# First layer-norm statistics: per-tile gram squares replaced, for groups 1 to 3, by a vector, scalar and tensor engine sum of squares spread over the second half of the kernel

A Trainium2 kernel in raw Bass, reviewed for correctness before it was run.

## The reference

~~~python
import numpy as np
import jax
import jax.numpy as jnp
def _softmax(x, axis=-1):
    return jax.nn.softmax(x, axis=axis)
def _gelu(x):
    return jax.nn.gelu(x, approximate=True)
def _silu(x):
    return jax.nn.silu(x)
def _sigmoid(x):
    return jax.nn.sigmoid(x)
def _layernorm(x, axis=-1, eps=1e-05):
    m = jnp.mean(x, axis=axis, keepdims=True)
    v = jnp.var(x, axis=axis, keepdims=True)
    return (x - m) / jnp.sqrt(v + eps)
def _scatter_add(tgt, idx, src, axis=0):
    return tgt.at[idx].add(src)
def _segment_sum(src, seg, n):
    return jax.ops.segment_sum(src, seg, n)
kernel_name = 'mk_seq_postln_d1_jaxref_r4_bc0ee2'
def setup_inputs(seed: int=0):
    np.random.seed(seed)
    _w = jnp.asarray
    def _L0_attn_setup():
        import math
        import jax, jax.numpy as jnp
        import numpy as np
        IN_F, OUT_F, HID = (1024, 1024, 1024)
        WINDOW, STRIPES = (6, 3)
        def make_sparse_mask(n_in=IN_F, n_out=OUT_F, window=WINDOW, stripes=STRIPES):
            m = np.zeros((n_in, n_out), dtype=np.float32)
            stride = int(math.sqrt(n_in))
            for k in range(stripes):
                ps = stride * k
                for i in range(0, n_in, window):
                    m[ps + i:ps + i + window, i:i + window] = 1.0
            mb = m.astype(bool)
            return jnp.asarray((mb | mb.T).astype(np.float32))
        key = jax.random.key(seed)
        k1, k2, k3, k4 = jax.random.split(key, 4)
        scale = 1.0 / math.sqrt(IN_F)
        x = jax.random.normal(k1, (8, 192, IN_F), dtype=jnp.float32)
        w1 = jax.random.normal(k2, (HID, IN_F), dtype=jnp.float32) * scale
        w2 = jax.random.normal(k3, (OUT_F, HID), dtype=jnp.float32) * scale
        b2 = jax.random.normal(k4, (OUT_F,), dtype=jnp.float32) * scale
        return {'x': x, 'w1': w1, 'w2': w2, 'b2': b2, 'sparse_mask': make_sparse_mask()}
    _L0_attn_in = _L0_attn_setup()
    def _L0_ffn_setup():
        import jax, jax.numpy as jnp
        import numpy as np
        B_L, B_H = (4, 8)
        LIN_SLOPE, LIN_INTER, EST_T = (1.0, 0.0, 64.0)
        BATCH, SEQ, IN_F, OUT_F = (4, 512, 1024, 1024)
        MAX_BITS = 8
        def dequant_kbit(qweight, lut, bit):
            O, I32 = (qweight.shape[1], qweight.shape[2])
            shifts = jnp.arange(32, dtype=jnp.int32)
            idx = jnp.zeros((O, I32 * 32), dtype=jnp.int32)
            for p in range(bit):
                bits = (qweight[p][:, :, None] >> shifts & 1).reshape(O, I32 * 32)
                idx = idx | bits << p
            return jnp.take_along_axis(lut, idx, axis=1)
        key = jax.random.key(seed)
        k = jax.random.split(key, 5)
        x = jax.random.normal(k[0], (BATCH, SEQ, IN_F), dtype=jnp.float32)
        qweight = jax.random.randint(k[1], (MAX_BITS, OUT_F, IN_F // 32), 0, 2147483647, dtype=jnp.int32)
        lut4 = jax.random.normal(k[2], (OUT_F, 2 ** B_L), dtype=jnp.float32) * 0.02
        lut8 = jax.random.normal(k[3], (OUT_F, 2 ** B_H), dtype=jnp.float32) * 0.02
        bias = jax.random.normal(k[4], (OUT_F,), dtype=jnp.float32) * 0.01
        return {'x': x, 'qweight': qweight, 'lut4': lut4, 'lut8': lut8, 'bias': bias}
    _L0_ffn_in = _L0_ffn_setup()
    _d = {'L0_attn_x': _L0_attn_in['x'], 'L0_attn_w1': _L0_attn_in['w1'], 'L0_attn_w2': _L0_attn_in['w2'], 'L0_attn_b2': _L0_attn_in['b2'], 'L0_attn_sparse_mask': _L0_attn_in['sparse_mask'], 'L0_ffn_qweight': _L0_ffn_in['qweight'], 'L0_ffn_lut4': _L0_ffn_in['lut4'], 'L0_ffn_lut8': _L0_ffn_in['lut8'], 'L0_ffn_bias': _L0_ffn_in['bias']}
    _x0 = _d['L0_attn_x']
    _d['L0_attn_x'] = jax.random.normal(jax.random.fold_in(jax.random.key(seed), 1), (4, 512, 1024), dtype=_x0.dtype)
    del _x0
    return _d
def reference(L0_attn_x, L0_attn_w1, L0_attn_w2, L0_attn_b2, L0_attn_sparse_mask, L0_ffn_qweight, L0_ffn_lut4, L0_ffn_lut8, L0_ffn_bias):
    def _L0_attn_ref(x, w1, w2, b2, sparse_mask):
        import math
        import jax, jax.numpy as jnp
        import numpy as np
        IN_F, OUT_F, HID = (1024, 1024, 1024)
        WINDOW, STRIPES = (6, 3)
        def make_sparse_mask(n_in=IN_F, n_out=OUT_F, window=WINDOW, stripes=STRIPES):
            m = np.zeros((n_in, n_out), dtype=np.float32)
            stride = int(math.sqrt(n_in))
            for k in range(stripes):
                ps = stride * k
                for i in range(0, n_in, window):
                    m[ps + i:ps + i + window, i:i + window] = 1.0
            mb = m.astype(bool)
            return jnp.asarray((mb | mb.T).astype(np.float32))
        attn = jnp.einsum('ds,td->st', w1, w2) * sparse_mask
        y = jnp.einsum('bds,st->bdt', x, attn) + b2
        return jax.nn.gelu(y, approximate=False)
    def _L0_ffn_ref(x, qweight, lut4, lut8, bias):
        import jax, jax.numpy as jnp
        import numpy as np
        B_L, B_H = (4, 8)
        LIN_SLOPE, LIN_INTER, EST_T = (1.0, 0.0, 64.0)
        BATCH, SEQ, IN_F, OUT_F = (4, 512, 1024, 1024)
        MAX_BITS = 8
        def dequant_kbit(qweight, lut, bit):
            O, I32 = (qweight.shape[1], qweight.shape[2])
            shifts = jnp.arange(32, dtype=jnp.int32)
            idx = jnp.zeros((O, I32 * 32), dtype=jnp.int32)
            for p in range(bit):
                bits = (qweight[p][:, :, None] >> shifts & 1).reshape(O, I32 * 32)
                idx = idx | bits << p
            return jnp.take_along_axis(lut, idx, axis=1)
        e = jnp.linalg.norm(x, axis=-1) * LIN_SLOPE + LIN_INTER
        mask = e > EST_T
        w_l = dequant_kbit(qweight, lut4, B_L)
        w_h = dequant_kbit(qweight, lut8, B_H)
        y_l = jnp.einsum('bsi,oi->bso', x, w_l)
        y_h = jnp.einsum('bsi,oi->bso', x, w_h)
        y = jnp.where(mask[..., None], y_h, y_l) + bias
        return y
    x = L0_attn_x
    x = _layernorm(x + _L0_attn_ref(x, L0_attn_w1, L0_attn_w2, L0_attn_b2, L0_attn_sparse_mask), axis=-1)
    x = _layernorm(x + _L0_ffn_ref(x, L0_ffn_qweight, L0_ffn_lut4, L0_ffn_lut8, L0_ffn_bias), axis=-1)
    return x
_drawn_inputs = setup_inputs
def setup_inputs(seed=0):
    import zlib
    import numpy as np
    out = dict(_drawn_inputs(seed))
    spreads = {}
    factors = {'L0_attn_b2': 3.691, 'L0_ffn_bias': 6.77}
    for name, (base, spread) in spreads.items():
        noise = np.random.default_rng([zlib.crc32(name.encode()), seed]).standard_normal(out[name].shape)
        drawn = base * np.exp(spread * noise) if base else spread * noise
        out[name] = jnp.asarray(drawn.astype(out[name].dtype))
    for name, factor in factors.items():
        out[name] = (out[name] * factor).astype(out[name].dtype)
    return out
~~~

## The kernel before

This version passed the check below.

Parts that the change does not touch are left out, as marked.

~~~python
import numpy as np
from contextlib import ExitStack
import concourse.bass as bass
from concourse import mybir
P = 128
EPS = 1e-5
EST_T = 64.0
LIN_SLOPE, LIN_INTER = 1.0, 0.0
GROUP = 512
WINDOW, STRIDE, STRIPES = 6, 32, 3
SIDE = P // 2
SPAN = STRIDE * (STRIPES - 1)
BITS = 8
REACH = -(-(SPAN + WINDOW - 1) // BITS) * BITS
EDGE = 4
def excess_rows(d):
    found = []
    for u in range(d // P):
        low = max(0, WINDOW * ((P * u - SPAN) // WINDOW))
        high = min(d, WINDOW * ((P * (u + 1) - 1) // WINDOW + 1) + SPAN)
        found += [(u, 0, r) for r in range(low, P * u - SIDE)]
        found += [(u, 1, r) for r in range(P * (u + 1) + SIDE, high)]
# ... lines 23 to 27 left out
def post_ln_block(nc, xt, xr, xe_in, w1d, w1e, w2d, w2e, b2c, mask, mask_b, mask_e, mask_rest, qbits, lut4, lut8, bias, out):
    f32, f32r, bf16 = mybir.dt.float32, mybir.dt.float32r, mybir.dt.bfloat16
    i32, u16, u8 = mybir.dt.int32, mybir.dt.uint16, mybir.dt.uint8
    ALU, ACT, AXIS = mybir.AluOpType, mybir.ActivationFunctionType, mybir.AxisListType
    GROUPS, KB = xt.shape[0], xt.shape[1]
    D = KB * P
    TILES = GROUPS * GROUP // P
    PER_GROUP = GROUP // P
    HALF = D // 2
    PAIRS = KB // 2
    LOW_BITS, HIGH_BITS = 4, 8
    WORDS = D // 32
    LEAVES = 8
    MERGES = 7
    BYTES = D // BITS
    LOW_BIT_OF_EACH = 0x0101
    STRIP = REACH + P + REACH
    BLOCKS = 2 * KB - 1
    FRONT = KB // 2
    ROW_PIECES = ((0, 1), (1, 2), (2, 4), (4, 6), (6, 8))
    Q_PIECES = ((0, 2), (2, 4), (4, 8))
    UNITS = sorted({u for u, _, _ in excess_rows(D)})
    E_ROWS = P // 8
    assert all(len(rows) <= E_ROWS for rows in excess_order(D))
    REST = mask_rest.shape[2]
    WARM_UP = 9
    HALF_BLOCKS = KB // 2
    QUARTER = D // 4
    WIDE = QUARTER + 2
    EARLY_PARTS = 2 * TILES
    STATS_AHEAD = 2
    LAST_PAIR = KB - 2
    LAST = TILES - 1
    LATE = (LAST_PAIR, LAST_PAIR + 1)
    X_ON_ACT = (1, 3)
    DECODE = LEAVES + 3
    EARLY_STEPS = [11, 1, 1, 1, 1, 2, 0, 0]
    MIX_STEPS = [(3, 3), (2, 1), (2, 1), (2, 0)]
    MIX_Z = {2: ((0, 0), (0, 1)), 3: ((0, 2), (0, 3))}
    FIRST_Z = [((1, 0), (1, 1)), ((1, 2),), ((1, 3),)] + [((2 + n // PAIRS, n % PAIRS),) for n in range(2 * PAIRS)] + [()] * 5
    FIRST_STEPS = [2, 2, 2, 1, 2, 2, 2, 1, 2, 2, 2, 2, 3, 2, 3, 2]
    SECOND_STEPS = [2] * 15 + [3]
    BESIDE = (0, 2, 1, 3, 5, 4, 6)
    HALVES = 2 * len(BESIDE)
    FIRST_TURN_GROUP = 0
    TURN_IN_FIRST = {6: 2, 12: 3}
    TURN_IN_SECOND = {1: 4, 6: 5, 11: 6}
    BAND_FIRST = FRONT
    def table_steps(bits):
        return 2 + 2 * bits + 2 * 2 ** bits
    ctx = ExitStack()
    with ctx:
        def sem(name):
            return ctx.enter_context(nc.semaphore(name))
        base = ctx.enter_context(nc.sbuf_tensor("arena", [P, 212 * 1024 - 4352], mybir.dt.uint8))
        origin = 16512
        KIB = 1024
        def at(name, kib, shape, dt):
            return nc.alloc_sbuf_tensor_at(name, [P] + shape, dt, offset=origin + int(kib * KIB))
        z = at("z", 0, [GROUPS, KB, GROUP], f32)
# ... lines 88 to 99 left out
        warm = at("warm", 140, [HALF], bf16)
        mix_hi = at("mix_hi", 144.25, [BLOCKS, P], f32r)
        mix_lo = at("mix_lo", 151.75, [BLOCKS, P], f32r)
        mix_raw = at("mix_raw", 151.75, [BLOCKS, P], f32)
        mix_e = at("mix_e", 159.25, [len(UNITS), P], f32r)
        xe = at("xe", 162.25, [2, GROUP], f32r)
        xe_raw = at("xe_raw", 166.25, [GROUP], f32)
        lin = at("lin", 128, [2, 2, KB, WIDE], f32r)
        parts = at("parts", 160.25, [8, WIDE], f32)
        leaf = at("leaf", 168.3125, [4, D], f32)
        rows = at("rows", 168.3125, [4, D], f32)
        dest = at("dest", 184.3125, [2, D], f32)
        off_band = at("off_band", 184.3125, [2, REST], f32)
        junk = at("junk", 192.3125, [D], bf16)
        planes = at("planes", 192.3125, [2, LOW_BITS, D], u8)
        q_low = at("q_low", 200.3125, [KB, LOW_BITS, WORDS], i32)
        bias_bc = at("bias_bc", 200.3125, [D], f32)
        eye2 = at("eye2", 204.3125, [2 * P], f32)
        lut = at("lut", 205.3125, [KB, 16], f32)
# ... lines 119 to 145 left out
        g_table_mean = at("g_table_mean", 198.25, [1], f32)
        acc = ctx.enter_context(nc.psum_tensor("acc", [P, 8, HALF], f32))
        (zsum, zsq, mean, mean_sq, var, rstd, sum2_first, sum2_second, neg_mean2, sq2, var2, rstd2, energy, norm,
         neg_halves, halves, small, high, spare) = (cols[:, n, :] for n in range(19))
        row_sum, neg_row_mean = spare[:, 0:KB], spare[:, KB:2 * KB]
        off_sum = small[:, 0:KB]
        clean, any_high, any_bad, one_col, off_total, warm_cell, is_low, low_sign = (small[:, KB + n:KB + n + 1] for n in range(8))
        lut_mean = energy[:, 0:KB]
        eye = eye2[:, P:2 * P]
        UNIT_BANKS, GRAM_BANKS, SUM_BANK = (4, 5, 6, 7, 0, 1, 2, 3), (4, 5), 7
        EXCESS_BANK_UNIT = FRONT
        def unit_bank(t):
            return acc[:, UNIT_BANKS[t], :]
        def halves_for(boundaries):
            return 2 * (1 + max(BESIDE.index(t) for t in boundaries if t in BESIDE))
        def turn_bank(b):
            return GRAM_BANKS[0] if b in (0, KB - 1) else 6
        def turned_rows(bank):
            return acc[:, bank:bank + 2, :].rearrange("p a (k c) -> p (a k) c", c=P)
# ... lines 165 to 184 left out
        planes_made, leaf_made, merged = sem("planes_made"), sem("leaf_made"), sem("merged")
        rows_summed, row_mean_made, centred = sem("rows_summed"), sem("row_mean_made"), sem("centred")
        w_ready, turned, lin_hi_made, lin_lo_made = (sem(n) for n in ("w_ready", "turned", "lin_hi_m", "lin_lo_m"))
        z_hi_made, z_lo_made = sem("z_hi_made"), sem("z_lo_made")
        spilled = [sem(f"spilled{s}") for s in range(8)]
        reloaded = [sem(f"reloaded{s}") for s in range(4)]
        part_done, saved, tile_done = sem("part_done"), sem("saved"), sem("tile_done")
        ones_made, g_ones_made = sem("ones_made"), sem("g_ones_made")
        gram_done, squares_read = sem("gram_done"), sem("squares_read")
        var1, rstd1 = sem("var1"), sem("rstd1")
        mean2, squared2, var2_made, rstd2_made = (sem(n) for n in ("mean2", "sq2", "var2m", "rstd2m"))
        normed = sem("normed")
        last_done, last_biased, last_counted, last_moments, last_var = (
            sem(n) for n in ("last_done", "last_biased", "last_counted", "last_moments", "last_var"))
        last_rstd, last_normed, last_stored = (sem(n) for n in ("last_rstd", "last_normed", "last_stored"))
        stored = [sem(f"stored{s}") for s in range(4)]
        off_summed, high_made = sem("off_summed"), sem("high_made")
        bad_made, flag_counted, flag_made = sem("bad_made"), sem("flag_counted"), sem("flag_made")
        biased, flag_step, norm_step, lut_step = (
# ... lines 204 to 225 left out
        def _(sp):
            rows1, rows2 = (w.rearrange("(d p) c -> p d c", p=P) for w in (w1d, w2d))
            turn_of = strip_of(FRONT - 1)[1], strip_of(FRONT + 1)[1], D
            def load_front(n):
                part = slice(*ROW_PIECES[n])
                sp.dma_start(w1[:, part, 0:HALF], rows1[:, part, 0:HALF]).then_inc(w_loaded[n], 16)
                sp.dma_start(w2[:, part, 0:turn_of[0]], rows2[:, part, 0:turn_of[0]]).then_inc(w_loaded[n], 16)
            def load_back(n, h):
                signal = w_loaded[len(ROW_PIECES) + 2 * n + h]
# ... lines 235 to 363 left out
        def _(pe):
# ... lines 365 to 396 left out
            def own(g, t):
# ... lines 398 to 409 left out
                nc.tensor.matmul(bank, lo, x_hi[:, t, :], start=False, stop=False)
            def excess(g, pair):
                pe.wait_ge(xe_lo_made, g + 1)
                if g == 0:
                    pe.wait_ge(mix_e_step, 7)
                if pair:
                    pe.wait_ge(mixed, HALVES * g + halves_for([(2, 5)[pair - 1]]))
                for tile, t in enumerate(UNITS[2 * pair:2 * pair + 2]):
                    rows = slice(tile * SIDE, (tile + 1) * SIDE)
                    nc.tensor.matmul(unit_bank(t), mix_e[rows, UNITS.index(t), :], xe[rows, g % 2, :],
                                     start=False, stop=False)
            def beside(g, t):
                if g == 0:
                    pe.wait_ge(mix_lo_made, t + 2)
                pe.wait_ge(x_lo_made, PAIRS * g + (t + 1) // 2 + 1)
                done = 2 * (1 + BESIDE.index(t))
                earlier = [u for u in (t - 1, t + 1) if u in BESIDE[:BESIDE.index(t)]]
# ... lines 427 to 436 left out
            def turn_row(row, bank, signal):
                for k in range(KB):
                    to = acc[:, bank + k // 4, (k % 4) * P:(k % 4 + 1) * P]
                    last = nc.tensor.transpose(to, by_block(row)[:, k, :], eye)
                last.then_inc(signal, 1)
            def turn(b):
                pe.wait_ge(w_ready, b + 1)
                if b == 0:
                    pe.wait_ge(gelu_done, KB * FIRST_TURN_GROUP + 2)
                elif b == KB - 1:
                    pe.wait_ge(squares_read, TILES)
                elif b > 1:
                    pe.wait_ge(lin_lo_made, b)
                if b >= 2:
                    pe.wait_ge(gelu_done, KB * GROUPS)
                turn_row(dest[:, b % 2, :], turn_bank(b), turned)
            front_strips()
            back_strips(0)
            back_strips(1)
            for g in range(GROUPS):
# ... lines 457 to 483 left out
            def tile_squares(j):
                g, c = divmod(j, PER_GROUP)
                cut = slice(c * P, (c + 1) * P)
                pe.wait_ge(z_lo_made, PAIRS * (g + 1))
                if j >= 2:
                    pe.wait_ge(squares_read, j - 1)
                else:
                    pe.wait_ge(gelu_done, KB * (GROUPS - 1) + UNIT_BANKS.index(GRAM_BANKS[j]) + 1)
                squares(GRAM_BANKS[j % 2], lambda k: zz[:, 1, g, k, cut], lambda k: zz[:, :, g, k, cut]).then_inc(gram_done, 1)
            def linear(bank, hi_of, lo_of, weights):
                for k in range(KB):
# ... lines 495 to 498 left out
                return last
            def linear_part(j, first, count, in_bank=None):
                g, c = divmod(j, PER_GROUP)
                cut = slice(c * P, (c + 1) * P)
# ... lines 503 to 512 left out
            def early_part(q, j):
                m = TILES * q + j
                pe.wait_ge(z_lo_made, PAIRS * (j // PER_GROUP + 1))
                pe.wait_ge(lin_lo_made, 2 * q + 2)
                if m == 0:
                    pe.wait_ge(ones_made, 2)
                if m < 4:
                    pe.wait_ge(gelu_done, KB * (GROUPS - 1) + UNIT_BANKS.index(m) + 1)
                if m >= 4:
                    pe.wait_ge(saved, m - 3)
                linear_part(j, q, 1).then_inc(part_done, 1)
            for j in range(STATS_AHEAD):
                tile_squares(j)
            for j in range(TILES):
                if STATS_AHEAD <= j + 1 < TILES:
                    tile_squares(j + 1)
                early_part(0, j)
                if j in TURN_IN_FIRST:
                    turn(TURN_IN_FIRST[j])
            for j in range(TILES):
                early_part(1, j)
                if j in TURN_IN_SECOND:
                    turn(TURN_IN_SECOND[j])
            for j in range(4):
                if j == 0:
                    pe.wait_ge(lin_lo_made, LAST_PAIR)
                pe.wait_ge(saved, EARLY_PARTS - 4 + j + 1)
                linear_part(j, 2, 1)
                if j == 0:
# ... lines 542 to 545 left out
                    linear_part(j, 3, 1).then_inc(tile_done, 1)
                elif j == LAST:
                    pe.wait_ge(biased, 2 * (j - 4) + 2)
                    linear_part(j, 2, 1).then_inc(last_done, 1)
                    pe.wait_ge(biased, 2 * (j - 3) + 2)
                    linear_part(j, 3, 1, (j + 1) % 4).then_inc(last_done, 1)
                else:
                    pe.wait_ge(biased, 2 * (j - 4) + 2)
                    linear_part(j, 2, 2).then_inc(tile_done, 1)
            pe.wait_ge(bad_made, 1)
            nc.tensor.matmul(acc[0:1, GRAM_BANKS[0], 0:1], any_bad, one_col, start=True, stop=True).then_inc(flag_counted, 1)
            pe.wait_ge(flag_made, 1)
            wanted = nc.tensor.value_load(flag[0:1, 0:1], min_val=0, max_val=1)
            with nc.tensor.If(wanted > 0):
                with pe.Fori(0, KB) as b:
                    with pe.Fori(0, KB) as t:
                        pe.wait_ge(g_w_lo, KB * b + t + 1)
                        for d in range(KB):
                            hi, lo = g_w_hi[:, 0, d, :], g_w_low[:, 0, d, :]
                            nc.tensor.matmul(acc[:, 0, 0:P], hi, g_w_hi[:, 1, d, :], start=d == 0, stop=False)
                            nc.tensor.matmul(acc[:, 0, 0:P], hi, g_w_low[:, 1, d, :], start=False, stop=False)
                            last = nc.tensor.matmul(acc[:, 0, 0:P], lo, g_w_hi[:, 1, d, :], start=False,
                                                    stop=d == KB - 1)
                        last.then_inc(g_mix_made, 1)
                with pe.Fori(0, GROUPS) as g:
                    for t in range(KB):
                        pe.wait_ge(g_residual, KB * g + t + 1)
                        for s in range(KB):
# ... lines 574 to 576 left out
                            nc.tensor.matmul(acc[:, 1, :], hi, g_x_low[:, :], start=False, stop=False)
                            nc.tensor.matmul(acc[:, 1, :], lo, g_x_hi[:, :], start=False, stop=s == KB - 1).then_inc(
                                g_mixed, 1)
                def general_pass(before):
                    with pe.Fori(0, TILES) as j:
                        pe.wait_ge(sems["z_lo"], j + (before + 1))
                        squares(GRAM_BANKS[0], lambda k: g_zs[:, 1, k, :], lambda k: g_zs[:, :, k, :])
                        for k in range(0, KB, 2):
                            last = nc.tensor.matmul(acc[:, SUM_BANK, :].rearrange("p (a k c) -> p a k c", a=2, k=2),
                                                    g_ones[:, :], g_zs[:, :, k:k + 2, :], start=k == 0,
                                                    stop=k == KB - 2)
                        last.then_inc(sems["gram"], 1)
                        for h in range(2):
                            linear(acc[:, h, :], lambda k: g_zs[:, 1, k, :], lambda k: g_zs[:, 0, k, :],
# ... lines 591 to 602 left out
        def _(act):
# ... lines 604 to 632 left out
            LEAF_TO = (None, 0, 1, 2, 3, 0, 1, 2)
            LEAF_AFTER = (None, 4 - MERGES, 6 - MERGES, 5 - MERGES, 0, 1, 3, 2)
# ... lines 635 to 720 left out
                if g + 1 == GROUPS:
                    make_lin_hi(1)
                gelu(g, 7)
            def save(q, j):
                m = TILES * q + j
                act.wait_ge(part_done, m + 1)
                if m >= 8:
                    act.wait_ge(spilled[m % 8], 16 * (m // 8))
                    if m < TILES + 8:
                        act.wait_ge(var1, 4 * (m - 8) + 1)
                width = QUARTER if q else WIDE
                nc.scalar.activation(parts[:, m % 8, 0:width], acc[:, j % 4, q * QUARTER:q * QUARTER + width],
                                     ACT.Copy).then_inc(saved, 1)
            def sum_off_band(b):
                act.wait_ge(off_loaded[b % 2], 16 * (b // 2 + 1))
                nc.scalar.activation(off_band[:, b % 2, :], off_band[:, b % 2, :], ACT.Abs,
                                     accum_out=off_sum[:, b:b + 1]).then_inc(off_summed, 1)
            def square2(j):
                act.wait_ge(mean2, 2 * j + 2)
                nc.scalar.activation(junk[:, :], rows[:, j % 4, :], ACT.Square, bias=neg_mean2[:, j:j + 1],
                                     accum_out=sq2[:, j:j + 1]).then_inc(squared2, 1)
            for j in range(TILES):
                for g, r in FIRST_Z[j]:
                    make_z_hi(g, r)
                done = decode_steps(FIRST_STEPS[j], done)
                save(0, j)
            for j in range(TILES):
                done = decode_steps(SECOND_STEPS[j], done)
                save(1, j)
            make_lin_hi(LAST_PAIR)
            make_lin_hi(LAST_PAIR + 1)
            for j in range(LAST):
                if j < KB:
                    sum_off_band(j)
                square2(j)
            act.wait_ge(flag_made, 1)
            wanted = nc.scalar.value_load(flag[0:1, 0:1], min_val=0, max_val=1)
            with nc.scalar.If(wanted > 0):
                with act.Fori(0, KB) as b:
                    with act.Fori(0, KB) as t:
                        act.wait_ge(g_w_loaded, 48 * KB * b + 48 * t + 48)
                        nc.scalar.activation(g_w_hi[:, :, :, :], g_w[:, :, :, :], ACT.Copy).then_inc(g_w_hi_made, 1)
                        act.wait_ge(g_masked, KB * b + t + 1)
                        nc.scalar.activation(g_mat_hi[:, bass.ds(b, 1), bass.ds(t, 1), :],
                                             g_kept[:, :].rearrange("p (a b c) -> p a b c", a=1, b=1),
# ... lines 766 to 774 left out
                def general_pass(before):
                    with act.Fori(0, GROUPS) as g:
                        with act.Fori(0, PER_GROUP) as c:
                            j = PER_GROUP * g + c
                            act.wait_ge(sems["stored"], 16 * PER_GROUP * g + 16 * c + (16 * before + 16))
                            nc.scalar.activation(g_zs[:, 1, :, :],
                                                 z[:, bass.ds(g, 1), :, bass.ds(c * P, P)].rearrange(
# ... lines 782 to 805 left out
        def _(dve):
# ... lines 807 to 880 left out
            MERGE = ((None, 1, 0, 1), (1, 1, 2, 3), (None, 2, 1, 3), (3, 1, 0, 5), (1, 1, 2, 7), (3, 2, 1, 7),
# ... lines 882 to 965 left out
            for g in range(GROUPS):
# ... lines 967 to 982 left out
                if g == GROUPS - 2:
                    done = decode_steps(MIX_STEPS[g][1], done)
            def read_squares(bank, square_sum, signal):
                gram = acc[:, bank, 0:2 * P]
                nc.vector.scalar_tensor_tensor(gram, gram, 1.0, eye2[:, :], ALU.mult, ALU.mult,
                                               accum_out=square_sum).then_inc(signal, 1)
            def add_bias(j, h):
                half = slice(h * HALF, (h + 1) * HALF)
                if h == 0:
                    dve.wait_ge(rstd1, j + 1)
                    if j == 0:
                        dve.wait_ge(bias_loaded, 16)
                    dve.wait_ge(reloaded[j % 4], 16 * (j // 4 + 1))
                    source = rows[:, j % 4, half]
                else:
                    dve.wait_ge(tile_done, j + 1)
                    source = acc[:, j % 4, :]
                total = (sum2_first, sum2_second)[h]
                nc.vector.scalar_tensor_tensor(rows[:, j % 4, half], source, rstd[:, j:j + 1], bias_bc[:, half], ALU.mult,
                                               ALU.add, accum_out=total[:, j:j + 1]).then_inc(biased, 1)
            def normalise2(j):
                dve.wait_ge(rstd2_made, j + 1)
                nc.vector.tensor_scalar(rows[:, j % 4, :], rows[:, j % 4, :], neg_mean2[:, j:j + 1],
                                        rstd2[:, j:j + 1], ALU.add, ALU.mult).then_inc(normed, 1)
            def collect_flag():
                dve.wait_ge(off_summed, KB)
                nc.vector.reduce_sum(off_total, off_sum, AXIS.X).then_inc(flag_step, 1)
                dve.wait_ge(high_made, 1)
                nc.vector.reduce_max(any_high, high, AXIS.X).then_inc(flag_step, 1)
                dve.wait_ge(flag_step, 2)
                nc.vector.tensor_scalar(clean, off_total, 0.0, None, ALU.is_equal).then_inc(flag_step, 1)
                dve.wait_ge(flag_step, 3)
                nc.vector.tensor_tensor(any_bad, any_high, clean, ALU.subtract).then_inc(bad_made, 1)
            def tile_squares(j):
                dve.wait_ge(gram_done, j + 1)
                read_squares(GRAM_BANKS[j % 2], zsq[:, j:j + 1], squares_read)
            for j in range(STATS_AHEAD):
                tile_squares(j)
            for j in range(TILES):
                if STATS_AHEAD <= j + 1 < TILES:
                    tile_squares(j + 1)
                for g, r in FIRST_Z[j]:
                    make_z_lo(g, r)
                done = decode_steps(FIRST_STEPS[j], done)
            for j in range(TILES):
                done = decode_steps(SECOND_STEPS[j], done)
            make_lin_lo(LAST_PAIR)
            make_lin_lo(LAST_PAIR + 1)
            def last_part(n):
                a, e = ((0, HALF), (HALF, HALF + QUARTER), (HALF + QUARTER, D))[n]
                if n == 0:
                    dve.wait_ge(reloaded[LAST % 4], 16 * (LAST // 4 + 1))
                    source = rows[:, LAST % 4, a:e]
                else:
                    dve.wait_ge(last_done, n)
                    source = acc[:, (LAST + n - 1) % 4, a - HALF:e - HALF]
                row = rows[:, LAST % 4, a:e]
                nc.vector.scalar_tensor_tensor(row, source, rstd[:, LAST:LAST + 1], bias_bc[:, a:e], ALU.mult,
                                               ALU.add).then_inc(last_biased, 1)
                dve.wait_ge(last_biased, n + 1)
                pieces = 2 if n == 0 else 1
                for m in range(pieces):
                    piece = row[:, m * QUARTER:(m + 1) * QUARTER]
                    nc.vector.bn_stats(counts[:, n + m if n == 0 else n + 1, :], piece).then_inc(last_counted, 1)
            def normalise_last():
                dve.wait_ge(last_rstd, 1)
                for h in range(2):
                    row = rows[:, LAST % 4, h * HALF:(h + 1) * HALF]
                    nc.vector.tensor_scalar(row, row, moments[:, 0:1], rstd2[:, LAST:LAST + 1], ALU.subtract,
                                            ALU.mult).then_inc(last_normed, 1)
            for j in range(LAST):
                add_bias(j, 0)
                if j:
                    normalise2(j - 1)
                add_bias(j, 1)
            last_part(0)
            normalise2(LAST - 1)
            collect_flag()
            last_part(1)
            last_part(2)
            dve.wait_ge(last_counted, 4)
            nc.vector.bn_aggr(moments[:, :], counts[:, :, :].rearrange("p a b -> p (a b)")).then_inc(last_moments, 1)
            dve.wait_ge(flag_counted, 1)
            nc.vector.tensor_scalar(flag[0:1, 0:1], acc[0:1, GRAM_BANKS[0], 0:1], 0.5 - P, None, ALU.is_gt).then_inc(
                flag_made, 1)
            normalise_last()
            dve.wait_ge(flag_made, 1)
            wanted = nc.vector.value_load(flag[0:1, 0:1], min_val=0, max_val=1)
            with nc.vector.If(wanted > 0):
                with dve.Fori(0, KB) as b:
                    with dve.Fori(0, KB) as t:
                        dve.wait_ge(g_w_hi_made, KB * b + t + 1)
                        nc.vector.tensor_tensor(g_w_low[:, :, :, :], g_w[:, :, :, :], g_w_hi[:, :, :, :].bitcast(f32),
                                                ALU.subtract).then_inc(g_w_lo, 1)
                        dve.wait_ge(g_mix_made, KB * b + t + 1)
                        nc.vector.tensor_tensor(by_bit(g_kept[:, :]), in_bytes(acc[:, 0, 0:P]),
# ... lines 1079 to 1081 left out
                        nc.vector.tensor_tensor(g_mat_low[:, bass.ds(b, 1), bass.ds(t, 1), :],
                                                g_kept[:, :].rearrange("p (a b c) -> p a b c", a=1, b=1),
                                                g_mat_hi[:, bass.ds(b, 1), bass.ds(t, 1), :].bitcast(f32),
                                                ALU.subtract).then_inc(g_mat_lo, 1)
                with dve.Fori(0, GROUPS) as g:
                    with dve.Fori(0, KB) as t:
                        for s in range(KB):
                            dve.wait_ge(g_x_hi_made, KB * KB * g + KB * t + s + 1)
                            nc.vector.tensor_tensor(g_x_low[:, :], g_x[:, :], g_x_hi[:, :].bitcast(f32),
                                                    ALU.subtract).then_inc(g_x_lo, 1)
                        dve.wait_ge(g_z_loaded, 16 * KB * g + 16 * t + 16)
                        dve.wait_ge(g_gelu, KB * g + t + 1)
                        part = z[:, bass.ds(g, 1), bass.ds(t, 1), :].rearrange("p g k n -> p (g k n)")
                        nc.vector.tensor_tensor(part, acc[:, 1, :], part, ALU.add).then_inc(g_residual, 1)
                def general_pass(before, blend):
                    with dve.Fori(0, GROUPS) as g:
# ... lines 1098 to 1132 left out
                def general_weights(bits, blocks_before, steps_before):
                    steps, leaves = table_steps(bits), 2 ** bits
                    for half in range(2):
                        with dve.Fori(0, HALF_BLOCKS) as c:
# ... lines 1137 to 1173 left out
                            nc.vector.tensor_tensor(block_, block_, eye.rearrange("p (w s) -> p s w", s=BITS),
                                                    ALU.add).then_inc(g_w_ready, 1)
                            dve.wait_ge(g_lin_hi_made, c + (before + 1))
                            part = bass.ds(c * P, P)
                            nc.vector.tensor_tensor(g_lin_low[half][:, :, part], turned_rows(5),
                                                    g_lin_hi[half][:, :, part].bitcast(f32),
                                                    ALU.subtract).then_inc(g_lin_lo, 1)
                    dve.wait_ge(g_lin_lo, blocks_before + KB + 1)
                general_weights(LOW_BITS, 0, 0)
# ... lines 1183 to 1187 left out
        def _(pool):
# ... lines 1189 to 1200 left out
            def mean_of_row(source, to, signal):
                nc.gpsimd.tensor_scalar(to, source, 1.0, -1.0 / D, ALU.add, ALU.mult).then_inc(signal, 1)
            def statistics1(c, total, step, before):
                nc.gpsimd.tensor_scalar(mean[:, c], total, 1.0 / D, None, ALU.mult).then_inc(step, 1)
                pool.wait_ge(step, before + 1)
                nc.gpsimd.tensor_tensor(mean_sq[:, c], mean[:, c], mean[:, c], ALU.mult).then_inc(step, 1)
                pool.wait_ge(step, before + 2)
                nc.gpsimd.tensor_scalar(var[:, c], zsq[:, c], 1.0 / D, mean_sq[:, c], ALU.mult,
                                        ALU.subtract).then_inc(step, 1)
                pool.wait_ge(step, before + 3)
                nc.gpsimd.tensor_scalar(mean_sq[:, c], var[:, c], EPS, None, ALU.add).then_inc(step, 1)
                pool.wait_ge(step, before + 4)
            def tile_statistics1(j):
                c = slice(j, j + 1)
                pool.wait_ge(squares_read, j + 1)
                pool.wait_ge(saved, j + 1)
                statistics1(c, parts[:, j % 8, QUARTER:QUARTER + 1], var1, 4 * j)
                nc.gpsimd.tensor_tensor(rstd[:, c], mean_sq[:, c], neg_halves[:, c], ALU.pow).then_inc(rstd1, 1)
            def mean_of_tile2(j):
                c = slice(j, j + 1)
                pool.wait_ge(biased, 2 * j + 2)
                nc.gpsimd.tensor_tensor(neg_mean2[:, c], sum2_first[:, c], sum2_second[:, c], ALU.add).then_inc(mean2, 1)
                pool.wait_ge(mean2, 2 * j + 1)
                nc.gpsimd.tensor_scalar(neg_mean2[:, c], neg_mean2[:, c], -1.0 / D, None, ALU.mult).then_inc(mean2, 1)
            def rstd_of_tile2(j):
                c = slice(j, j + 1)
                pool.wait_ge(squared2, j + 1)
                nc.gpsimd.tensor_scalar(var2[:, c], sq2[:, c], 1.0 / D, EPS, ALU.mult, ALU.add).then_inc(var2_made, 1)
                pool.wait_ge(var2_made, j + 1)
                nc.gpsimd.tensor_tensor(rstd2[:, c], var2[:, c], neg_halves[:, c], ALU.pow).then_inc(rstd2_made, 1)
            def find_high(c, step, before, signal):
                nc.gpsimd.tensor_tensor(energy[:, c], var[:, c], rstd[:, c], ALU.mult).then_inc(step, 1)
                pool.wait_ge(step, before + 1)
                nc.gpsimd.tensor_tensor(energy[:, c], energy[:, c], rstd[:, c], ALU.mult).then_inc(step, 1)
                pool.wait_ge(step, before + 2)
                nc.gpsimd.tensor_scalar(energy[:, c], energy[:, c], float(D), None, ALU.mult).then_inc(step, 1)
                pool.wait_ge(step, before + 3)
                nc.gpsimd.tensor_tensor(norm[:, c], energy[:, c], halves[:, c], ALU.pow).then_inc(step, 1)
                pool.wait_ge(step, before + 4)
                nc.gpsimd.tensor_scalar(norm[:, c], norm[:, c], LIN_SLOPE, LIN_INTER, ALU.mult, ALU.add).then_inc(step, 1)
                pool.wait_ge(step, before + 5)
                nc.gpsimd.tensor_scalar(high[:, c], norm[:, c], EST_T, None, ALU.is_gt).then_inc(signal, 1)
            def add_x(g, r):
                pool.wait_ge(gelu_done, KB * g + 2 * r + 2)
                if g:
                    pool.wait_ge(residual_done[r], 16 * g)
                nc.gpsimd.dma_start(z[:, g, 2 * r:2 * r + 2, :], xr[g, 2 * r:2 * r + 2].rearrange("k p n -> p k n"),
                                    accum_op=ALU.add).then_inc(residual_done[r], 16)
            for g in range(GROUPS):
                for r in range(PAIRS):
                    add_x(g, r)
                if g == 0:
                    pool.wait_ge(masked, KB)
                    pool.wait_ge(mix_e_step, 7)
                    nc.gpsimd.memset(lin[:, 0, 0, :, QUARTER:WIDE].bitcast(f32), 1.0).then_inc(ones_made, 1)
                    nc.gpsimd.memset(lin[:, 0, 1, :, QUARTER:WIDE].bitcast(f32), 0.0).then_inc(ones_made, 1)
            for j in range(TILES):
                tile_statistics1(j)
            pool.wait_ge(rstd1, TILES)
            find_high(slice(0, TILES), norm_step, 0, high_made)
            for j in range(LAST):
                if j:
                    rstd_of_tile2(j - 1)
                mean_of_tile2(j)
            rstd_of_tile2(LAST - 1)
            pool.wait_ge(last_moments, 1)
            nc.gpsimd.tensor_scalar(var2[:, LAST:], moments[:, 1:2], EPS, None, ALU.add).then_inc(last_var, 1)
            pool.wait_ge(last_var, 1)
            nc.gpsimd.tensor_tensor(rstd2[:, LAST:], var2[:, LAST:], neg_halves[:, LAST:], ALU.pow).then_inc(last_rstd, 1)
            pool.wait_ge(flag_made, 1)
            wanted = nc.gpsimd.value_load(flag[0:1, 0:1], min_val=0, max_val=1)
            with nc.gpsimd.If(wanted > 0):
                nc.gpsimd.memset(g_cell[:, 0:1], 0.0).then_inc(g_mat_lo, 1)
                nc.gpsimd.memset(g_cell[:, 1:2], 0.0).then_inc(g_mixed, 1)
# ... lines 1275 to 1280 left out
                def general_pass(before, blend):
                    for j in range(before, before + TILES):
                        pool.wait_ge(sems["stats"], 2 * j + 2)
                        statistics1(first, zsum[:, first], sems["var1"], 4 * j)
                        nc.gpsimd.tensor_tensor(rstd[:, first], mean_sq[:, first], neg_halves[:, first],
                                                ALU.pow).then_inc(sems["rstd1"], 1)
                        if blend:
                            pool.wait_ge(sems["rstd1"], j + 1)
                            find_high(first, sems["norm"], 5 * (j - before), sems["high"])
                        pool.wait_ge(sems["biased"], 2 * j + 2)
                        nc.gpsimd.tensor_tensor(var2[:, first], sum2_first[:, first], sum2_second[:, first],
                                                ALU.add).then_inc(sems["total2"], 1)
                        pool.wait_ge(sems["total2"], j + 1)
                        nc.gpsimd.tensor_scalar(neg_mean2[:, first], var2[:, first], -1.0 / D, None,
                                                ALU.mult).then_inc(sems["mean2"], 1)
                        pool.wait_ge(sems["squared2"], j + 1)
                        nc.gpsimd.tensor_scalar(var2[:, first], sq2[:, first], 1.0 / D, EPS, ALU.mult,
                                                ALU.add).then_inc(sems["var2"], 1)
                        pool.wait_ge(sems["var2"], j + 1)
                        nc.gpsimd.tensor_tensor(rstd2[:, first], var2[:, first], neg_halves[:, first],
# ... lines 1301 to 1309 left out
def kernel(L0_attn_x, L0_attn_w1, L0_attn_w2, L0_attn_b2, L0_attn_sparse_mask, L0_ffn_qweight, L0_ffn_lut4,
# ... lines 1311 to 1374 left out
    args = [nc.dram_tensor(f"in_{name}", a.shape, mybir.dt.from_np(a.dtype), kind="ExternalInput").ap()
            for name, a in arrays.items()]
    out = nc.dram_tensor("out_rows", (tokens, d), mybir.dt.float32, kind="ExternalOutput").ap()
# ... lines 1378 to 1381 left out
~~~

## The change

The tensor engine spends many matmuls on gram products only to read their diagonals for the first norm's sum of squares. This version keeps that method for group 0. For groups 1 to 3 it rebuilds z on the vector engine, squares it on the scalar engine, adds the eight blocks into one, and reduces over partitions with four one-column matmuls per group. The work is spread behind the output tiles through `SUM_STEPS`, the row statistics are done one group at a time, and the decode steps are rebalanced.

~~~diff
--- before.py
+++ after.py
@@ -55,8 +55,14 @@
     QUARTER = D // 4
     WIDE = QUARTER + 2
     EARLY_PARTS = 2 * TILES
     STATS_AHEAD = 2
+    GRAM_TILES = PER_GROUP
+    SQUARE_BANK = {1: 5, 2: 6, 3: 7}
+    SQUARES_BEHIND = {1: 1, 6: 2, 10: 3}
+    STATISTICS_BEHIND = {2: 1, 6: 2, 10: 3}
+    SUM_STEPS = {1: ((2, 0),), 2: ((2, 1),), 3: ((2, 2), (2, 3)), 4: ((2, 4), (2, 5)), 5: ((2, 6), (2, 7)),
+                 6: ((3, 0), (3, 1)), 7: ((3, 2), (3, 3)), 8: ((3, 4), (3, 5)), 9: ((3, 6), (3, 7))}
     LAST_PAIR = KB - 2
     LAST = TILES - 1
     LATE = (LAST_PAIR, LAST_PAIR + 1)
     X_ON_ACT = (1, 3)
@@ -64,10 +70,10 @@
     EARLY_STEPS = [11, 1, 1, 1, 1, 2, 0, 0]
     MIX_STEPS = [(3, 3), (2, 1), (2, 1), (2, 0)]
     MIX_Z = {2: ((0, 0), (0, 1)), 3: ((0, 2), (0, 3))}
     FIRST_Z = [((1, 0), (1, 1)), ((1, 2),), ((1, 3),)] + [((2 + n // PAIRS, n % PAIRS),) for n in range(2 * PAIRS)] + [()] * 5
-    FIRST_STEPS = [2, 2, 2, 1, 2, 2, 2, 1, 2, 2, 2, 2, 3, 2, 3, 2]
-    SECOND_STEPS = [2] * 15 + [3]
+    FIRST_STEPS = [2, 2, 2, 1, 1, 2, 1, 2, 1, 2, 2, 2, 2, 2, 2, 2]
+    SECOND_STEPS = [3, 2, 2, 3, 2, 2, 2, 3, 2, 2, 2, 3, 2, 2, 2, 3]
     BESIDE = (0, 2, 1, 3, 5, 4, 6)
     HALVES = 2 * len(BESIDE)
     FIRST_TURN_GROUP = 0
     TURN_IN_FIRST = {6: 2, 12: 3}
@@ -105,8 +111,10 @@
         xe = at("xe", 162.25, [2, GROUP], f32r)
         xe_raw = at("xe_raw", 166.25, [GROUP], f32)
         lin = at("lin", 128, [2, 2, KB, WIDE], f32r)
         parts = at("parts", 160.25, [8, WIDE], f32)
+        whole = [at(f"whole{n}", kib, [2, GROUP], f32) for n, kib in enumerate((160.25, 196.3125, 164.28125))]
+        square_sum = at("square_sum", 194.3125, [GROUP], f32)
         leaf = at("leaf", 168.3125, [4, D], f32)
         rows = at("rows", 168.3125, [4, D], f32)
         dest = at("dest", 184.3125, [2, D], f32)
         off_band = at("off_band", 184.3125, [2, REST], f32)
@@ -151,8 +159,9 @@
         off_sum = small[:, 0:KB]
         clean, any_high, any_bad, one_col, off_total, warm_cell, is_low, low_sign = (small[:, KB + n:KB + n + 1] for n in range(8))
         lut_mean = energy[:, 0:KB]
         eye = eye2[:, P:2 * P]
+        WHOLE_STEPS, WHOLE_IN = (0, 1, 2, 4), (0, 1, 2, 1)
         UNIT_BANKS, GRAM_BANKS, SUM_BANK = (4, 5, 6, 7, 0, 1, 2, 3), (4, 5), 7
         EXCESS_BANK_UNIT = FRONT
         def unit_bank(t):
             return acc[:, UNIT_BANKS[t], :]
@@ -190,9 +199,10 @@
         reloaded = [sem(f"reloaded{s}") for s in range(4)]
         part_done, saved, tile_done = sem("part_done"), sem("saved"), sem("tile_done")
         ones_made, g_ones_made = sem("ones_made"), sem("g_ones_made")
         gram_done, squares_read = sem("gram_done"), sem("squares_read")
-        var1, rstd1 = sem("var1"), sem("rstd1")
+        mean1, var1, rstd1 = sem("mean1"), sem("var1"), sem("rstd1")
+        whole_made, squared1, squares_added = (sem(n) for n in ("whole_made", "squared1", "squares_added"))
         mean2, squared2, var2_made, rstd2_made = (sem(n) for n in ("mean2", "sq2", "var2m", "rstd2m"))
         normed = sem("normed")
         last_done, last_biased, last_counted, last_moments, last_var = (
             sem(n) for n in ("last_done", "last_biased", "last_counted", "last_moments", "last_var"))
@@ -443,9 +453,9 @@
                 pe.wait_ge(w_ready, b + 1)
                 if b == 0:
                     pe.wait_ge(gelu_done, KB * FIRST_TURN_GROUP + 2)
                 elif b == KB - 1:
-                    pe.wait_ge(squares_read, TILES)
+                    pe.wait_ge(squares_read, GRAM_TILES)
                 elif b > 1:
                     pe.wait_ge(lin_lo_made, b)
                 if b >= 2:
                     pe.wait_ge(gelu_done, KB * GROUPS)
@@ -520,12 +530,18 @@
                     pe.wait_ge(gelu_done, KB * (GROUPS - 1) + UNIT_BANKS.index(m) + 1)
                 if m >= 4:
                     pe.wait_ge(saved, m - 3)
                 linear_part(j, q, 1).then_inc(part_done, 1)
+            def group_squares(g):
+                pe.wait_ge(squares_added, PAIRS * g)
+                for c in range(PER_GROUP):
+                    last = nc.tensor.matmul(acc[:, SQUARE_BANK[g], c:c + 1], square_sum[:, c * P:(c + 1) * P], one_col,
+                                            start=True, stop=True)
+                last.then_inc(gram_done, 1)
             for j in range(STATS_AHEAD):
                 tile_squares(j)
             for j in range(TILES):
-                if STATS_AHEAD <= j + 1 < TILES:
+                if STATS_AHEAD <= j + 1 < GRAM_TILES:
                     tile_squares(j + 1)
                 early_part(0, j)
                 if j in TURN_IN_FIRST:
                     turn(TURN_IN_FIRST[j])
@@ -551,8 +567,10 @@
                     linear_part(j, 3, 1, (j + 1) % 4).then_inc(last_done, 1)
                 else:
                     pe.wait_ge(biased, 2 * (j - 4) + 2)
                     linear_part(j, 2, 2).then_inc(tile_done, 1)
+                if j in SQUARES_BEHIND:
+                    group_squares(SQUARES_BEHIND[j])
             pe.wait_ge(bad_made, 1)
             nc.tensor.matmul(acc[0:1, GRAM_BANKS[0], 0:1], any_bad, one_col, start=True, stop=True).then_inc(flag_counted, 1)
             pe.wait_ge(flag_made, 1)
             wanted = nc.tensor.value_load(flag[0:1, 0:1], min_val=0, max_val=1)
@@ -726,16 +744,21 @@
                 act.wait_ge(part_done, m + 1)
                 if m >= 8:
                     act.wait_ge(spilled[m % 8], 16 * (m // 8))
                     if m < TILES + 8:
-                        act.wait_ge(var1, 4 * (m - 8) + 1)
+                        act.wait_ge(mean1, m - 7)
                 width = QUARTER if q else WIDE
                 nc.scalar.activation(parts[:, m % 8, 0:width], acc[:, j % 4, q * QUARTER:q * QUARTER + width],
                                      ACT.Copy).then_inc(saved, 1)
             def sum_off_band(b):
                 act.wait_ge(off_loaded[b % 2], 16 * (b // 2 + 1))
                 nc.scalar.activation(off_band[:, b % 2, :], off_band[:, b % 2, :], ACT.Abs,
                                      accum_out=off_sum[:, b:b + 1]).then_inc(off_summed, 1)
+            def square_whole(g, r):
+                n = PAIRS * (g - 1) + r
+                act.wait_ge(whole_made, n + 1)
+                part = whole[WHOLE_IN[r]][:, :, :]
+                nc.scalar.activation(part, part, ACT.Square).then_inc(squared1, 1)
             def square2(j):
                 act.wait_ge(mean2, 2 * j + 2)
                 nc.scalar.activation(junk[:, :], rows[:, j % 4, :], ACT.Square, bias=neg_mean2[:, j:j + 1],
                                      accum_out=sq2[:, j:j + 1]).then_inc(squared2, 1)
@@ -747,13 +770,20 @@
             for j in range(TILES):
                 done = decode_steps(SECOND_STEPS[j], done)
                 save(1, j)
             make_lin_hi(LAST_PAIR)
+            square_whole(1, 0)
+            square_whole(1, 1)
             make_lin_hi(LAST_PAIR + 1)
+            square_whole(1, 2)
+            square_whole(1, 3)
             for j in range(LAST):
                 if j < KB:
                     sum_off_band(j)
                 square2(j)
+                for g, n in SUM_STEPS.get(j, ()):
+                    if n in WHOLE_STEPS:
+                        square_whole(g, WHOLE_STEPS.index(n))
             act.wait_ge(flag_made, 1)
             wanted = nc.scalar.value_load(flag[0:1, 0:1], min_val=0, max_val=1)
             with nc.scalar.If(wanted > 0):
                 with act.Fori(0, KB) as b:
@@ -988,9 +1018,9 @@
                                                accum_out=square_sum).then_inc(signal, 1)
             def add_bias(j, h):
                 half = slice(h * HALF, (h + 1) * HALF)
                 if h == 0:
-                    dve.wait_ge(rstd1, j + 1)
+                    dve.wait_ge(rstd1, j // PER_GROUP + 1)
                     if j == 0:
                         dve.wait_ge(bias_loaded, 16)
                     dve.wait_ge(reloaded[j % 4], 16 * (j // 4 + 1))
                     source = rows[:, j % 4, half]
@@ -1015,20 +1045,59 @@
                 nc.vector.tensor_tensor(any_bad, any_high, clean, ALU.subtract).then_inc(bad_made, 1)
             def tile_squares(j):
                 dve.wait_ge(gram_done, j + 1)
                 read_squares(GRAM_BANKS[j % 2], zsq[:, j:j + 1], squares_read)
+            def make_whole(g, r):
+                if (g, r) == (1, 0):
+                    for slot in range(4):
+                        dve.wait_ge(spilled[slot], 16 * (EARLY_PARTS // 8))
+                if (g, r) == (1, 2):
+                    for slot in range(4, 8):
+                        dve.wait_ge(spilled[slot], 16 * (EARLY_PARTS // 8))
+                pair = slice(2 * r, 2 * r + 2)
+                nc.vector.tensor_tensor(whole[WHOLE_IN[r]][:, :, :], zz[:, 0, g, pair, :].bitcast(f32),
+                                        zz[:, 1, g, pair, :].bitcast(f32), ALU.add).then_inc(whole_made, 1)
+            def add_squares(g, r):
+                dve.wait_ge(squared1, PAIRS * (g - 1) + r + 1)
+                if r > 1:
+                    dve.wait_ge(squares_added, PAIRS * (g - 1) + r - 1)
+                total = whole[0][:, :, :]
+                nc.vector.tensor_tensor(total, total, whole[WHOLE_IN[r]][:, :, :], ALU.add).then_inc(squares_added, 1)
+            def fold_squares(g):
+                dve.wait_ge(squares_added, PAIRS * g - 1)
+                if g > 1:
+                    dve.wait_ge(gram_done, GRAM_TILES + g - 1)
+                nc.vector.tensor_tensor(square_sum[:, :], whole[0][:, 0, :], whole[0][:, 1, :], ALU.add).then_inc(
+                    squares_added, 1)
+            def sum_step(g, n):
+                if n in WHOLE_STEPS:
+                    make_whole(g, WHOLE_STEPS.index(n))
+                elif n == 7:
+                    fold_squares(g)
+                else:
+                    add_squares(g, (3, 5, 6).index(n) + 1)
+            def read_sums(g):
+                dve.wait_ge(gram_done, GRAM_TILES + g)
+                nc.vector.tensor_copy(zsq[:, PER_GROUP * g:PER_GROUP * (g + 1)],
+                                      acc[:, SQUARE_BANK[g], 0:PER_GROUP]).then_inc(squares_read, 1)
             for j in range(STATS_AHEAD):
                 tile_squares(j)
             for j in range(TILES):
-                if STATS_AHEAD <= j + 1 < TILES:
+                if STATS_AHEAD <= j + 1 < GRAM_TILES:
                     tile_squares(j + 1)
                 for g, r in FIRST_Z[j]:
                     make_z_lo(g, r)
                 done = decode_steps(FIRST_STEPS[j], done)
             for j in range(TILES):
                 done = decode_steps(SECOND_STEPS[j], done)
+            sum_step(1, 0)
+            sum_step(1, 1)
             make_lin_lo(LAST_PAIR)
+            sum_step(1, 2)
+            sum_step(1, 3)
             make_lin_lo(LAST_PAIR + 1)
+            for n in range(4, 8):
+                sum_step(1, n)
             def last_part(n):
                 a, e = ((0, HALF), (HALF, HALF + QUARTER), (HALF + QUARTER, D))[n]
                 if n == 0:
                     dve.wait_ge(reloaded[LAST % 4], 16 * (LAST // 4 + 1))
@@ -1054,8 +1123,12 @@
                 add_bias(j, 0)
                 if j:
                     normalise2(j - 1)
                 add_bias(j, 1)
+                for g, n in SUM_STEPS.get(j, ()):
+                    sum_step(g, n)
+                if j in STATISTICS_BEHIND:
+                    read_sums(STATISTICS_BEHIND[j])
             last_part(0)
             normalise2(LAST - 1)
             collect_flag()
             last_part(1)
@@ -1209,13 +1282,26 @@
                                         ALU.subtract).then_inc(step, 1)
                 pool.wait_ge(step, before + 3)
                 nc.gpsimd.tensor_scalar(mean_sq[:, c], var[:, c], EPS, None, ALU.add).then_inc(step, 1)
                 pool.wait_ge(step, before + 4)
-            def tile_statistics1(j):
-                c = slice(j, j + 1)
-                pool.wait_ge(squares_read, j + 1)
+            def tile_mean1(j):
                 pool.wait_ge(saved, j + 1)
-                statistics1(c, parts[:, j % 8, QUARTER:QUARTER + 1], var1, 4 * j)
+                nc.gpsimd.tensor_scalar(mean[:, j:j + 1], parts[:, j % 8, QUARTER:QUARTER + 1], 1.0 / D, None,
+                                        ALU.mult).then_inc(mean1, 1)
+            def group_statistics1(g):
+                c = slice(PER_GROUP * g, PER_GROUP * (g + 1))
+                if g == 0:
+                    pool.wait_ge(squares_read, GRAM_TILES)
+                    pool.wait_ge(mean1, TILES)
+                else:
+                    pool.wait_ge(squares_read, GRAM_TILES + g)
+                nc.gpsimd.tensor_tensor(mean_sq[:, c], mean[:, c], mean[:, c], ALU.mult).then_inc(var1, 1)
+                nc.gpsimd.tensor_scalar(var[:, c], zsq[:, c], 1.0 / D, None, ALU.mult).then_inc(var1, 1)
+                pool.wait_ge(var1, 4 * g + 2)
+                nc.gpsimd.tensor_tensor(var[:, c], var[:, c], mean_sq[:, c], ALU.subtract).then_inc(var1, 1)
+                pool.wait_ge(var1, 4 * g + 3)
+                nc.gpsimd.tensor_scalar(mean_sq[:, c], var[:, c], EPS, None, ALU.add).then_inc(var1, 1)
+                pool.wait_ge(var1, 4 * g + 4)
                 nc.gpsimd.tensor_tensor(rstd[:, c], mean_sq[:, c], neg_halves[:, c], ALU.pow).then_inc(rstd1, 1)
             def mean_of_tile2(j):
                 c = slice(j, j + 1)
                 pool.wait_ge(biased, 2 * j + 2)
@@ -1254,15 +1340,19 @@
                     pool.wait_ge(mix_e_step, 7)
                     nc.gpsimd.memset(lin[:, 0, 0, :, QUARTER:WIDE].bitcast(f32), 1.0).then_inc(ones_made, 1)
                     nc.gpsimd.memset(lin[:, 0, 1, :, QUARTER:WIDE].bitcast(f32), 0.0).then_inc(ones_made, 1)
             for j in range(TILES):
-                tile_statistics1(j)
-            pool.wait_ge(rstd1, TILES)
-            find_high(slice(0, TILES), norm_step, 0, high_made)
+                tile_mean1(j)
+            group_statistics1(0)
             for j in range(LAST):
                 if j:
                     rstd_of_tile2(j - 1)
                 mean_of_tile2(j)
+                if j in STATISTICS_BEHIND:
+                    group_statistics1(STATISTICS_BEHIND[j])
+                    if STATISTICS_BEHIND[j] == GROUPS - 1:
+                        pool.wait_ge(rstd1, GROUPS)
+                        find_high(slice(0, TILES), norm_step, 0, high_made)
             rstd_of_tile2(LAST - 1)
             pool.wait_ge(last_moments, 1)
             nc.gpsimd.tensor_scalar(var2[:, LAST:], moments[:, 1:2], EPS, None, ALU.add).then_inc(last_var, 1)
             pool.wait_ge(last_var, 1)
~~~

## The check

The check is the build for the chip, then a run in the instruction-level simulator with its race detector on. The run must end, and the outputs must be finite and agree with the reference within bounds. The ways it can end:

A. it passes
B. a data race: two accesses to the same memory (SBUF, PSUM or DRAM) that nothing orders, a PSUM bank conflict among them
C. a semaphore race: a wait that different increments can meet, or an increment or clear that is not ordered with a wait and can change what the wait sees
D. deadlock or hang: instructions wait on each other for ever, whether the build finds the cycle, the simulator stops, or the run times out
E. NaN or inf turns up in an output or on the way
F. wrong values: finite, but they differ from the reference by more than the check allows
G. a read of memory that was never written or still holds another tile's data, or an access out of bounds
H. the build refuses the kernel: no space, an operand or instruction that the hardware rules do not allow, or a check of the builder such as low-precision accumulation
I. the chip stops the program with an error

## The review, before the run

**Memory reuse.**
- `parts` slots are 1032 bytes. Slots 0–3 span 160.25–164.28125 KiB and contain `whole[0]`. Slots 4–7 contain `whole[2]`.
- `make_whole` waits for `spilled[slot] >= 64`, which is all four spills of each slot.
- The Pool read of a slot by `tile_mean1` is covered through `act.wait_ge(mean1, m - 7)`: m=8 needs 1, m=23 needs 16. The later save and spill follow from that.
- `whole[1]` is the second `planes` buffer, and `square_sum` is the upper half of the first. Both are written by DVE after its last decode step. Its merges should already have waited for the leaves ACT made from those planes.
- `junk` ends at 194.3125, where `square_sum` begins. `whole[1]` ends where `bias_bc` begins.

**Chain inside a group.**
- `whole_made` and `squared1` rise by four per group, and the wait indices match.
- `squares_added` rises by three adds and one fold. The waits 4(g-1)+1, 4(g-1)+2, 4g-1 and 4g match.
- r3 reuses `whole[1]` after add r1 read it. This is a write after a read on the same in-order engine, with no semaphore. ACT's part is ordered by `squared1`. Every read after write does have a wait.
- `fold_squares` for g>1 waits for `gram_done >= 4+g-1`, so PE has finished with `square_sum`.

**PSUM.**
- Bank 5 was last used by the gram tiles and by `turn(7)`; banks 6 and 7 by `turn(6)`.
- Block 7's lin must be made before the last-quarter `linear_part`, so those banks are free at j=1, 6 and 10. Output tiles use banks 0–3 and the flag uses bank 4.
- Four `start=True, stop=True` matmuls in one bank clear bits but not data, per the Trainium skill's PSUM page. Each column is a complete sum.
- All 128 rows are written before `read_sums` reads four columns.

**Counts.**
- `gram_done` goes 4 then 5, 6, 7, and `squares_read` does the same. `turn(KB - 1)` was lowered to `GRAM_TILES`.
- `var1` gets four increments per group; the waits 4g+2, 4g+3 and 4g+4 fit.
- `rstd1` is one per group, matching `j // PER_GROUP + 1`.

**Deadlock in the output loop.**
- Group 1 is folded before DVE's loop. PE reduces it after j=1, DVE reads it after j=2, and Pool finishes it after `mean_of_tile2(2)`, before DVE needs it at j=4.
- Group 2 is folded at DVE j=5, reduced after PE j=6, read at DVE j=6, and needed at j=8.
- Group 3 is folded at j=9, reduced and read at j=10, and needed at j=12.
- On ACT each `square_whole` follows `square2(j)`, whose mean Pool produces before it blocks in `group_statistics1`.
- Before the loop, add r1 needs `squared1 >= 2`. ACT does those two squares before `make_lin_hi(LAST_PAIR + 1)`, so there is no cycle.

**Decode rebalance, the place that deserves the least trust.**
- FIRST+SECOND was 32+33 and is 28+37. With 31 earlier steps the total stays 96.
- That total looks like 8×11 plus a tail of 8, which puts block b ready at 11(b+1)+8 steps, or 10, 21, 32, 43 and 54 after the first 31.
- While PE waits in turns 2 to 6, ACT can reach 13, 24, 35, 47 and 58, so each turn can be met.
- The block 3 lin must fall within 31 steps (34 before) so that `early_part(1, 0)` can start. `decode_steps` is not shown, so this is inferred. Only a placement in the last three steps of the old slack would hang.

**Numerics and types.**
- hi+lo restores z in fp32, the squares and sums stay fp32, and `square_sum` and `one_col` are both fp32 operands.
- `any_bad` already relies on `one_col` being all ones.
- E[z²]−mean² is the same formula as before.
- `find_high` runs after all four `rstd1` increments, and `collect_flag` waits for `high_made`.

Chances: A 82%, B 5%, C 2%, D 5%, E 1%, F 2%, G 1%, H 2%, I 0%.

Forecast: A

## The result

The version failed with a data race.

~~~text
RaceCondition: Single-core race (core 0)
WRITE(whole1_72) without proper synchronization with prior op READ(whole1_72) which is DVE instruction #236, but this WRITE is only synchronized with DVE instructions through #233.
Prior Instruction I-5336 : DVE TensorTensor wait:S[squared1]>=2 out=[dt.float32@whole0_71_set:[[1024, 128], [1, 1024]]] in=[dt.float32@whole0_71_set:[[1024, 128], [1, 1024]], dt.float32@whole1_72_set:[[1024, 128], [1, 1024]]] op=AluOpType.add  update:S[squares_added]++1
Current Instruction I-5339 : DVE TensorTensor out=[dt.float32@whole1_72_set:[[1024, 128], [1, 1024]]] in=[dt.float32@zz_50_set+7168:[[32768, 128], [1, 1024]], dt.float32@zz_50_set+23552:[[32768, 128], [1, 1024]]] op=AluOpType.add  update:S[whole_made]++1
~~~

## The repair

A later version passed the same check. Against the failing version:

~~~diff
--- before.py
+++ after.py
@@ -1047,18 +1047,22 @@
                 dve.wait_ge(gram_done, j + 1)
                 read_squares(GRAM_BANKS[j % 2], zsq[:, j:j + 1], squares_read)
             def make_whole(g, r):
                 if (g, r) == (1, 0):
                     for slot in range(4):
                         dve.wait_ge(spilled[slot], 16 * (EARLY_PARTS // 8))
                 if (g, r) == (1, 2):
                     for slot in range(4, 8):
                         dve.wait_ge(spilled[slot], 16 * (EARLY_PARTS // 8))
+                if r == 0 and g > 1:
+                    dve.wait_ge(squares_added, PAIRS * (g - 1))
+                elif r == 3:
+                    dve.wait_ge(squares_added, PAIRS * (g - 1) + 1)
                 pair = slice(2 * r, 2 * r + 2)
                 nc.vector.tensor_tensor(whole[WHOLE_IN[r]][:, :, :], zz[:, 0, g, pair, :].bitcast(f32),
                                         zz[:, 1, g, pair, :].bitcast(f32), ALU.add).then_inc(whole_made, 1)
             def add_squares(g, r):
                 dve.wait_ge(squared1, PAIRS * (g - 1) + r + 1)
                 if r > 1:
                     dve.wait_ge(squares_added, PAIRS * (g - 1) + r - 1)
                 total = whole[0][:, :, :]
                 nc.vector.tensor_tensor(total, total, whole[WHOLE_IN[r]][:, :, :], ALU.add).then_inc(squares_added, 1)
~~~

## Why

**The fault.** `WHOLE_IN = (0, 1, 2, 1)` gives the fourth block pair the same buffer as the second. `make_whole(g, 3)` therefore overwrites `whole[1]`, which `add_squares(g, 1)` has just read. Nothing on the vector engine waits for that read to finish before the write.

**Order of events on DVE, group 1.**
- `sum_step(1, 1)` is `make_whole(1, 1)`, which writes `whole[1]`.
- `sum_step(1, 3)` is `add_squares(1, 1)`. It waits for `squared1` to reach 0 + 1 + 1 = 2, reads `whole[0]` and `whole[1]`, and raises `squares_added` to 1. This is the prior instruction in the message, with `wait:S[squared1]>=2`.
- After `make_lin_lo(LAST_PAIR + 1)`, `sum_step(1, 4)` is `make_whole(1, 3)`, because `WHOLE_STEPS.index(4)` is 3. It carries no wait of its own; the `spilled` waits apply only at r = 0 and r = 2.

The operands confirm the identity of the writer. Group 1, block 6 of `zz` starts at 8·512 + 6·512 = 7168. The other half starts 16384 later, at 23552. Both offsets are in the message.

**Why the checker sees no order.** `squared1 >= 2` proves that ACT squared `whole[1]`, which proves that `make_whole(1, 1)` was done. It proves nothing about the add that waits on it. The message says DVE is synchronized only through #233, and the read is #236. If `make_lin_lo(LAST_PAIR)` counts as one instruction, #233 is exactly `make_whole(1, 1)`; its body is not printed, so that is an inference.

The missing wait does exist in the code, one step too late. `add_squares(1, 2)` waits for `squares_added >= 1`, but it comes right after the write.

**The repair.** The line that removes the reported race is `dve.wait_ge(squares_added, PAIRS * (g - 1) + 1)` under `r == 3`. For group 1 it waits for 1, which is the completion of `add_squares(1, 1)`. It does the same for groups 2 and 3, where read and write lie in neighbouring trips (j = 3 and 4, j = 7 and 8). It is a real ordering edge and does not merely silence the check. It cannot hang, because the add it awaits stands earlier in the same queue.

The branch `r == 0 and g > 1` has nothing to do with the printed message. It orders the write of `whole[0]` after the previous group's fold, which reads it.
- For group 2 the printed lines already seem to give this order. At j = 1 `normalise2(0)` waits on `rstd2_made`, which goes back to `add_bias(0, 1)`, and that stands behind the fold of group 1.
- For group 3 they do not. `make_whole(3, 0)` runs at j = 6, the fold of group 2 ran at the end of j = 5, and `normalise2(5)` reaches back only to `add_bias(5, 1)`, in front of that fold. This would probably have been the next report (not run).

The other reuses of the `whole` buffers from step to step are covered. `fold_squares` waits for all three adds before the next group writes `whole[1]`. `add_squares(g, 3)` waits for the add that read `whole[2]`.

**Not settled.** The run stopped at the first race. Neither branch of the repair was run without the other.

## On a chip

Harm on a chip is doubtful, and no chip run is shown. The Trainium skill's page "VectorE: DVE Perf Modes" says the pipe drains after each op, though a next op that is not held starts earlier, and the stale data it measures between two DVE ops with no semaphore is in a read after a write, which one intervening op removes; here an earlier read meets a later write, with `make_lin_lo(LAST_PAIR + 1)` in between. So the objection shown is the checker's, and the page does not measure this write-after-read case.

## The review in hindsight

The review found the exact place and then dismissed it: "This is a write after a read on the same in-order engine, with no semaphore." It assumed that queue order on one engine counts as synchronization, and forecast A with B at 5%. No printed line supports that assumption for the vector engine. The Trainium skill's page on VectorE also warns that the drain between two DVE ops is not a data fence in the read-after-write case.

The code offered a further sign. In group 1 `add_squares` with r = 2 waits for `squares_added >= 1`, the very edge needed, but only after `make_whole(1, 3)` has written. Asking at that write which semaphore value DVE had already observed gives `squared1 >= 2`. That reaches `make_whole(1, 1)` and not the add.

The review also did not look at `whole[0]` between the fold of one group and `make_whole` of the next. The count for group 3 shows no edge there either.

Its counts of `squares_added`, `gram_done` and `rstd1` contradict nothing in the run or the repair. The decode rebalance, named as the place of least trust, was not what failed.

## What to carry to other kernels

When a change makes a scratch buffer serve twice, list every reader of the first contents and find the semaphore wait or explicit drain that proves each one done before the second write, readers on the writing engine included. The race detector counted a write after a read on one engine as unsynchronized, although program order puts them in sequence. A wait that the reader passed does not prove the reader itself done, and a fitting wait placed after the write does not help.
